# A change to a kernel

A Trainium2 kernel in Tile. Each change is traced through the code before it is run; then its result is given, and at the end why.

## The inputs

From the reference program:

~~~python
kernel_name = 'mk_macaron_d4_jaxref_r8_278f67'
~~~

The reference program's inputs, by name, type and shape:

~~~text
L0_attn_x: float32 [1, 2048, 128]
L0_attn_Wq: float32 [128, 1024]
L0_attn_Wk: float32 [128, 256]
L0_attn_Wv: float32 [128, 256]
L0_attn_Wconv: float32 [1536, 4]
L0_attn_Wa: float32 [128, 16]
L0_attn_Walpha: float32 [128, 16]
L0_attn_Wb: float32 [128, 4]
L0_attn_A_log: float32 [16]
L0_attn_dt_bias: float32 [16]
L0_attn_norm_w: float32 [64]
L0_attn_Wo: float32 [1024, 128]
L0_ffn_router_w: float32 [8, 128]
L0_ffn_router_b: float32 [8]
L0_ffn_expert_w: float32 [8, 128, 128]
L0_ffn_expert_b: float32 [8, 128]
L1_attn_W_in: float32 [128, 384]
L1_attn_b_in: float32 [384]
L1_attn_W_out: float32 [128, 128]
L1_attn_b_out: float32 [128]
L1_ffn_rw1: float32 [128, 128]
L1_ffn_rb1: float32 [128]
L1_ffn_rw2: float32 [128, 8]
L1_ffn_rb2: float32 [8]
L1_ffn_we1: float32 [8, 128, 512]
L1_ffn_be1: float32 [8, 512]
L1_ffn_we2: float32 [8, 512, 128]
L1_ffn_be2: float32 [8, 128]
L2_attn_guidance_trajectories: float32 [64, 128]
L2_ffn_router_gate: float32 [8, 128]
L2_ffn_w_gate: float32 [8, 512, 128]
L2_ffn_router_up: float32 [8, 128]
L2_ffn_w_up: float32 [8, 512, 128]
L2_ffn_router_down: float32 [8, 512]
L2_ffn_w_down: float32 [8, 128, 512]
L3_attn_a: float32 [128]
L3_attn_b: float32 [128]
L3_attn_w_out: float32 [128, 128]
L3_attn_b_out: float32 [128]
L3_ffn_router_w: float32 [128, 16]
L3_ffn_wg_r: float32 [16, 128, 32]
L3_ffn_wu_r: float32 [16, 128, 32]
L3_ffn_wd_r: float32 [16, 32, 128]
L3_ffn_wg_s: float32 [2, 128, 64]
L3_ffn_wu_s: float32 [2, 128, 64]
L3_ffn_wd_s: float32 [2, 64, 128]
~~~

## The kernel

This version passes the check below. Parts that the changes do not touch are left out, as marked.

~~~python
from contextlib import ExitStack
import numpy as np
import concourse.bass as bass
import concourse.tile as tile
from concourse import bass_utils, mybir
from concourse._compat import with_exitstack
F32 = mybir.dt.float32
BF16 = mybir.dt.bfloat16
AF = mybir.ActivationFunctionType
ALU = mybir.AluOpType
AX = mybir.AxisListType
PSUM = bass.MemoryType.PSUM
DRAM = bass.MemoryType.DRAM
P = 128
T = 2048
NT = T // P
# ... lines 17 to 23 stand in the diff
    def __init__(self, ctx, tc, ins):
        self.tc, self.nc, self.ins = tc, tc.nc, ins
        nc = self.nc
        self.cpool = ctx.enter_context(tc.tile_pool(name="const", bufs=1))
        self.xnpool = ctx.enter_context(tc.tile_pool(name="xnpool", bufs=2))
        self.x = self.keep("x", [P, T])
        for b in range(NB):
            nc.sync.dma_start(self.x[:, blk(b)], ins["xT"][:, blk(b)])
        c = self.load("c128", [P, C_END])
        self.vec = self.load("vec", [P, V_END])
        self.row = self.keep("row", [P, R_END])
# ... lines 35 to 43 stand in the diff
            sel8, sel16 = self.load("sel8", [24, 8, P], pool), self.load("sel16", [48, 4, P], pool)
            self.sel8, self.sel16 = self.half("sel8_bf", sel8), self.half("sel16_bf", sel16)
        self.ones = self.keep("ones", [P, P])
        nc.vector.memset(self.ones, 1.0)
        self.avg = self.keep("avg", [P, P])
        nc.vector.memset(self.avg, 1.0 / P)
        self.eps = self.keep("eps", [P, 2])
        nc.vector.memset(self.eps[:, 0:1], 1e-5)
        nc.vector.memset(self.eps[:, 1:2], 1e-6)
    def keep(self, name, shape):
        return self.cpool.tile(shape, F32, tag=name, name=name)
    def half(self, name, src):
        t = self.cpool.tile(list(src.shape), BF16, tag=name, name=name)
        self.nc.vector.tensor_copy(t, src)
        return t
    def load(self, name, shape, pool=None, tag=None):
        t = (pool or self.cpool).tile(shape, F32, tag=tag or name, name=name)
        self.nc.sync.dma_start(t, self.ins[name])
        return t
    def col(self, at):
        return self.vec[:, at : at + 1]
    def layernorm(self):
        nc, tc = self.nc, self.tc
        xn = self.xnpool.tile([P, T], F32, tag="xn", name="xn")
        with tc.tile_pool(name="ln_s", bufs=2) as sp, tc.tile_pool(
            name="ln_p", bufs=3, space=PSUM
        ) as pp:
            var = pp.tile([P, BLK], F32, tag="var", name="ln_var", bufs=1)
            for b in range(NB):
                mean = pp.tile([P, BLK], F32, tag="bc", name="ln_mean")
                nc.tensor.matmul(mean, lhsT=self.avg, rhs=self.x[:, blk(b)], start=True, stop=True)
                nc.vector.tensor_tensor(xn[:, blk(b)], self.x[:, blk(b)], mean, ALU.subtract)
                sq = sp.tile([P, BLK], F32, tag="sq", name="ln_sq")
                nc.scalar.activation(sq, xn[:, blk(b)], AF.Square)
                nc.tensor.matmul(
                    var[32 * b : 32 * b + 32], lhsT=self.avg[:, 0:32], rhs=sq, start=True, stop=True
# ... lines 80 to 84 left out
            for b in range(NB):
                rb = pp.tile([P, BLK], F32, tag="bc", name="ln_rb")
                at = slice(32 * b, 32 * b + 1)
# ... lines 88 to 104 left out
    def router(self, sp, pp, lg, E, mode, bias=None):
# ... lines 106 to 112 left out
        if mode != "top1":
            l2 = sp.tile([P, 4, E], F32, tag="l2", name="rt_l2")
            nc.vector.scalar_tensor_tensor(l2, mask, -BIG, l, ALU.mult, ALU.add)
            _, oh2 = self.first_of_max(sp, l2, E, 2)
# ... lines 117 to 135 left out
        parts = sp.tile([P, 4, 3, E], BF16, tag="parts", name="rt_parts")
# ... lines 137 to 166 left out
    def add_to_x(self, b, y, factor):
        xb = self.x[:, blk(b)]
        self.nc.vector.scalar_tensor_tensor(xb, y, factor, xb, ALU.mult, ALU.add)
def split3(nc, out, src, rest):
    nc.vector.tensor_copy(out[:, 0], src)
    nc.vector.tensor_tensor(rest, src, out[:, 0], ALU.subtract)
    nc.vector.tensor_copy(out[:, 1], rest)
    nc.vector.tensor_tensor(out[:, 2], rest, out[:, 1], ALU.subtract)
def blk(b):
    return slice(b * BLK, (b + 1) * BLK)
def tok(b, i):
    return slice(b * BLK + i * P, b * BLK + (i + 1) * P)
def over(a, n):
    return a.unsqueeze(2).to_broadcast([a.shape[0], a.shape[1], n])
def moe_top1(net, w):
    nc, tc = net.nc, net.tc
    xn = net.layernorm()
    with tc.tile_pool(name="f0_s", bufs=2) as sp, tc.tile_pool(name="f0_p", bufs=2, space=PSUM) as pp:
        def route(b):
            lg = net.logits(pp, lambda i, k: xn[:, tok(b, i)], [w["rw0"]], 8)
            return net.router(sp, pp, lg, 8, "top1", net.row[:, R_RB0 : R_RB0 + 8])
        def experts(b, ct):
            y = pp.tile([P, BLK], F32, tag="y", name="f0_y")
            for e in range(8):
                cb = net.spread(pp, net.sel8[:, e, :], ct)
                xs = sp.tile([P, BLK], F32, tag="xs", name="f0_xs", bufs=3)
                nc.vector.tensor_tensor(xs, xn[:, blk(b)], cb, ALU.mult)
                nc.tensor.matmul(y, lhsT=w["w0"][:, e, :], rhs=xs, start=e == 0, stop=False)
            net.biases(y, w["eb0"], ct)
            net.add_to_x(b, y, 0.5)
        ahead = route(0)
        for b in range(NB):
            ct, ahead = ahead, route(b + 1) if b + 1 < NB else None
            experts(b, ct)
def gated_attention(net, w):
    nc, tc = net.nc, net.tc
# ... lines 203 to 368 stand in the diff
                lo = 64 * (step == 2)
                for h in range(2):
                    nc.tensor.matmul(
                        u_ps[64 * h : 64 * h + 64, :],
                        lhsT=kv[:, i, 2 * p + h, lo : lo + 64],
                        rhs=a[:, h, :],
                        start=True,
                        stop=first,
                        skip_group_check=True,
                    )
                if not first:
# ... lines 380 to 386 stand in the diff
                            skip_group_check=True,
                        )
                u3 = u_ps.rearrange("p (r t) -> p r t", r=4)
                if step < 2:
                    xq = sp.tile([P, 4, P], F32, tag="xq", name="ga_xq", bufs=4)
                    nc.vector.scalar_tensor_tensor(xq, u3, -0.25, qc, ALU.mult, ALU.add)
# ... lines 393 to 480 stand in the diff
    with tc.tile_pool(name="f1_s", bufs=2) as sp, tc.tile_pool(name="f1_p", bufs=2, space=PSUM) as pp:
        def route(b):
            r_ps = pp.tile([P, BLK], F32, tag="sm", name="f1_r_ps")
            nc.tensor.matmul(r_ps, lhsT=w["rw1"], rhs=xn[:, blk(b)], start=True, stop=True)
            r1 = sp.tile([P, BLK], F32, tag="r1", name="f1_r1")
            nc.scalar.activation(r1, r_ps, AF.Silu, bias=net.col(V_RB1))
            lg = net.logits(pp, lambda i, k: r1[:, i * P : (i + 1) * P], [w["rw2"]], 8)
            return net.router(sp, pp, lg, 8, "top2", net.row[:, R_RB2 : R_RB2 + 8])
        def experts(b, ct):
# ... lines 490 to 500 left out
            for e in range(8):
                cb = net.spread(pp, net.sel8[:, e, :], ct)
                h = sp.tile([P, 4, BLK], F32, tag="h", name="f1_h")
                hs = sp.tile([P, 4, BLK], F32, tag="hs", name="f1_hs")
                for c in range(4):
                    h_ps = pp.tile([P, BLK], F32, tag="h", name="f1_h_ps")
                    nc.tensor.matmul(
                        h_ps,
                        lhsT=w["we1"][:, e, c * P : (c + 1) * P],
                        rhs=xn[:, blk(b)],
# ... lines 511 to 513 left out
                    nc.scalar.activation(h[:, c, :], h_ps, AF.Silu, bias=net.col(V_BE1 + 4 * e + c))
# ... lines 515 to 523 left out
        ahead = route(0)
        for b in range(NB):
            ct, ahead = ahead, route(b + 1) if b + 1 < NB else None
            experts(b, ct)
def full_attention(net, w):
    nc, tc = net.nc, net.tc
    xn = net.layernorm()
    scale = 8.0**-0.5
    K, KS, LEAD = 72, 75, 14
    units = [(g, b) for g in range(4) for b in range(NB)]
    with ExitStack() as ctx:
        dp = ctx.enter_context(tc.tile_pool(name="fa_d", bufs=1, space=DRAM))
        kp = ctx.enter_context(tc.tile_pool(name="fa_k", bufs=1))
        sp = ctx.enter_context(tc.tile_pool(name="fa_s", bufs=2))
        pp = ctx.enter_context(tc.tile_pool(name="fa_p", bufs=1, space=PSUM))
        qd = [dp.tile([3, P, BLK], BF16, name=f"fa_qd{b}") for b in range(NB)]
        kd = dp.tile([3, P, T], BF16, name="fa_kd")
# ... lines 541 to 549 left out
        def temp(name):
            return sp.tile([P, BLK], F32, tag="t", name=name, bufs=5)
        def project(s, b):
            ps = narrow("fa_qk_ps")
# ... lines 554 to 560 left out
            parts = sp.tile([P, 3, BLK], BF16, tag="parts", name="fa_parts", bufs=3)
# ... lines 562 to 570 left out
        def load_keys(g):
            ks = sp.tile([KS, 4, T], BF16, tag="ks", name="fa_ks")
            stacks[g] = ks
            for j in range(3):
                rows = kd[j].rearrange("(f h) t -> f (h t)", h=16)[:, 4 * g * T : 4 * (g + 1) * T]
# ... lines 576 to 583 left out
        def load_queries(g, b):
            qs = sp.tile([KS, 4, BLK], BF16, tag="qs", name="fa_qs", bufs=5)
            shifted[g, b] = qs
            rows = qd[b].rearrange("i (f h) t -> (i f) (h t)", h=16)
            rows = rows[:, 4 * g * BLK : 4 * (g + 1) * BLK]
# ... lines 589 to 592 left out
        def values(g):
            v = sp.tile([P, NT, P], F32, tag="v", name="fa_v")
            values_of[g] = v
            for b in range(NB):
                ps = narrow("fa_v_ps").rearrange("p (i c) -> p i c", i=4)
# ... lines 598 to 629 left out
        def shift(qs, nm):
            ps = narrow("fa_m_ps")[0:16, 0:P]
# ... lines 632 to 682 left out
        def output(b):
            dense = lambda d: d[b].rearrange("h (c t) -> (h c) t", t=64)
            rc = sp.tile([P, 64], F32, tag="rc", name="fa_rc")
            nc.sync.dma_start(rc, dense(dd))
            yield
            nc.vector.reciprocal(rc, rc)
            nc.sync.dma_start(dense(dr), rc)
            den = temp("fa_den")
            nc.sync.dma_start(den, dr[b].unsqueeze(1).to_broadcast([16, 8, BLK]))
            yield
            nc.vector.tensor_tensor(den, o_all[:, blk(b)], den, ALU.mult)
            y = narrow("fa_y")
            nc.tensor.matmul(y, lhsT=w["wout1"], rhs=den, start=True, stop=True)
            yield
            xb = net.x[:, blk(b)]
            nc.vector.scalar_tensor_tensor(xb, y, net.col(V_BO), xb, ALU.add, ALU.add)
            yield
# ... lines 700 to 719 left out
        ahead = first_pass()
# ... lines 721 to 743 left out
    xn = net.layernorm()
    with tc.tile_pool(name="f2_s", bufs=2) as sp, tc.tile_pool(name="f2_p", bufs=2, space=PSUM) as pp:
# ... lines 746 to 784 left out
                ms = sp.tile([P, 4, BLK], F32, tag="ms", name="f2_ms")
# ... lines 786 to 796 left out
        ahead, before = route(0), None
# ... lines 798 to 804 left out
def guided_attention(net, w):
    nc, tc = net.nc, net.tc
    xn = net.layernorm()
    with ExitStack() as ctx:
        kp = ctx.enter_context(tc.tile_pool(name="g_k", bufs=1))
        sp = ctx.enter_context(tc.tile_pool(name="g_s", bufs=2))
        pp = ctx.enter_context(tc.tile_pool(name="g_p", bufs=2, space=PSUM))
# ... lines 812 to 835 left out
        def length(out, b):
            sq = sp.tile([P, 4, P], F32, tag="sq", name="g_sq")
# ... lines 838 to 840 left out
        for b in range(NB):
            ps = pp.tile([P, BLK], F32, tag="a", name="g_d_ps")
# ... lines 843 to 868 left out
        nc.scalar.activation(mw, mag, AF.Tanh, scale=2.0)
# ... lines 870 to 872 left out
        for b in range(NB):
            at = slice(4 * b, 4 * b + 4)
# ... lines 875 to 903 left out
        for b in range(NB):
            sums = []
            for name, src in (("num", bl), ("den", mwb)):
                ps = pp.tile([P, BLK], F32, tag=name, name=f"g_{name}")
# ... lines 908 to 929 left out
def moe_glu(net, w):
    nc, tc = net.nc, net.tc
    xn = net.layernorm()
    with tc.tile_pool(name="f3_s", bufs=2) as sp, tc.tile_pool(name="f3_p", bufs=2, space=PSUM) as pp:
# ... lines 934 to 936 left out
        def experts(b, ct):
            y = pp.tile([P, BLK], F32, tag="y", name="f3_y", bufs=1)
            for c in range(5):
                c = (c + 4) % 5
                at = slice(c * P, (c + 1) * P)
                g_ps = pp.tile([P, BLK], F32, tag="g", name="f3_g", bufs=2)
                nc.tensor.matmul(g_ps, lhsT=w["wg3"][:, at], rhs=xn[:, blk(b)], start=True, stop=True)
                u_ps = pp.tile([P, BLK], F32, tag="u", name="f3_u", bufs=1)
                nc.tensor.matmul(u_ps, lhsT=w["wu3"][:, at], rhs=xn[:, blk(b)], start=True, stop=True)
                h = sp.tile([P, BLK], F32, tag="h", name="f3_h", bufs=3)
                nc.scalar.activation(h, g_ps, AF.Silu)
                nc.vector.tensor_tensor(h, h, u_ps, ALU.mult)
                if c < 4:
                    cb = net.spread(pp, net.sel16[:, c, :], ct)
# ... lines 951 to 953 left out
        ahead = route(0)
        for b in range(NB):
            ct, ahead = ahead, route(b + 1) if b + 1 < NB else None
            experts(b, ct)
def ssm(net, w):
    nc, tc = net.nc, net.tc
    xn = net.layernorm()
    with tc.tile_pool(name="ss_s", bufs=2) as sp, tc.tile_pool(name="ss_p", bufs=2, space=PSUM) as pp:
        ah = sp.tile([P, 1], F32, tag="ah", name="ss_ah")
        nc.scalar.activation(ah, net.col(V_A), AF.Tanh)
        rate = sp.tile([P, BLK], F32, tag="rate", name="ss_rate")
        nc.vector.tensor_copy(rate, ah.to_broadcast([P, BLK]))
        y = sp.tile([P, T], F32, tag="y", name="ss_y", bufs=1)
        for b in range(NB):
            bx = sp.tile([P, BLK], F32, tag="bx", name="ss_bx")
            nc.vector.tensor_scalar(bx, xn[:, blk(b)], net.col(V_B), None, ALU.mult)
            start = y[:, b * BLK - 1 : b * BLK] if b else 0.0
            nc.vector.tensor_tensor_scan(y[:, blk(b)], rate, bx, start, ALU.mult, ALU.add)
            o = pp.tile([P, BLK], F32, tag="o", name="ss_o")
            nc.tensor.matmul(o, lhsT=w["wout3"], rhs=y[:, blk(b)], start=True, stop=True)
# ... lines 974 to 982 stand in the diff
    "gt": (64, P),
    "rw3": (P, 16), "wg3": (P, 640), "wu3": (P, 640), "wd3": (P, 5, P), "wout3": (P, P),
}
class Weights(dict):
    def __init__(self, net, pool, names):
        super().__init__()
        self.net, self.pool = net, pool
        for name in names:
            self[name] = net.load(name, list(_SHAPES[name]), pool)
    def parts(self, names):
        with self.net.tc.tile_pool(name="w_parts", bufs=2) as pool:
            for name in names:
                rows, n = _SHAPES[name]
                src = self.net.load(name, [rows, n], pool, tag="src")
                rest = pool.tile([rows, n], F32, tag="rest", name=f"{name}_r")
                self[name] = self.pool.tile([rows, 3, n], BF16, tag=name, name=f"{name}_3")
                split3(self.net.nc, self[name], src, rest)
    def large(self, pool, names):
        for name in names:
            self[name] = self.net.load(name, list(_SHAPES[name]), pool, tag="large")
@with_exitstack
def macaron_kernel(ctx: ExitStack, tc: tile.TileContext, ins, out):
    nc = tc.nc
    net = Net(ctx, tc, ins)
# ... lines 1007 to 1013 stand in the diff
    w.update(Weights(net, small, ["rw1", "rw2"]))
    large = ctx.enter_context(tc.tile_pool(name="w_large", bufs=2))
    w.large(large, ["we1", "we2"])
    rest = ["wqk", "wv1", "wout1", "rg2", "ru2", "rd2", "gt"]
    w.update(Weights(net, small, rest))
    moe_top1(net, w)
    moe_silu(net, w)
    full_attention(net, w)
    late = ctx.enter_context(tc.tile_pool(name="w_late", bufs=1))
    w.update(Weights(net, late, ["wg2", "rw3", "wg3", "wu3", "wd3", "wout3"]))
# ... lines 1024 to 1029 left out
    ssm(net, w)
    moe_glu(net, w)
    for b in range(NB):
        nc.sync.dma_start(out[:, blk(b)], net.x[:, blk(b)])
def _constants():
    f = np.float32
    i = np.arange(P)
# ... lines 1037 to 1043 stand in the diff
        j = d - (s - n)
# ... lines 1045 to 1060 stand in the diff
    out[..., 0:8] = a.reshape(lead + (4, 4, 8))
    return out.reshape(lead + (4, P))
def _layout(t):
    a = {}
    a["xT"] = t["L0_attn_x"][0].T
    a.update(_constants())
    a["rw0"] = t["L0_ffn_router_w"].T
    a["w0"] = t["L0_ffn_expert_w"].transpose(2, 0, 1)
    a["eb0"] = np.concatenate([t["L0_ffn_expert_b"]] * 3)
    heads = lambda m: m.reshape(m.shape[0], 2, 2, 4, 64).transpose(0, 1, 3, 2, 4).reshape(-1, 8, P)
# ... lines 1071 to 1078 stand in the diff
    a["we2"] = t["L1_ffn_we2"].reshape(8, 4, P, P).transpose(2, 0, 1, 3)
    a["be2"] = np.concatenate([t["L1_ffn_be2"]] * 3)
    swap = lambda m: m.reshape(m.shape[:-1] + (16, 8)).swapaxes(-1, -2).reshape(m.shape)
    w_in = t["L1_attn_W_in"].reshape(P, 3, P)
    a["wqk"] = swap(w_in[:, 0:2])
    a["wv1"] = _head_pad(w_in[:, 2])
    a["wout1"] = t["L1_attn_W_out"]
    a["rg2"], a["ru2"] = t["L2_ffn_router_gate"].T, t["L2_ffn_router_up"].T
    a["rd2"] = t["L2_ffn_router_down"].T.reshape(4, P, 8).transpose(1, 0, 2)
    a["wg2"] = t["L2_ffn_w_gate"].transpose(2, 0, 1)
    a["wu2"] = t["L2_ffn_w_up"].transpose(2, 0, 1)
    a["wd2"] = t["L2_ffn_w_down"].transpose(2, 0, 1).reshape(4, P, 8, P).transpose(1, 0, 2, 3)
    a["gt"] = t["L2_attn_guidance_trajectories"]
    a["rw3"] = t["L3_ffn_router_w"]
    both = lambda r, s: np.concatenate(
        [t[r].transpose(1, 0, 2).reshape(P, 512), t[s].transpose(1, 0, 2).reshape(P, P)], axis=1
    )
    a["wg3"] = both("L3_ffn_wg_r", "L3_ffn_wg_s")
    a["wu3"] = both("L3_ffn_wu_r", "L3_ffn_wu_s")
    a["wd3"] = np.concatenate(
        [t["L3_ffn_wd_r"].reshape(4, P, P), t["L3_ffn_wd_s"].reshape(1, P, P)]
    ).transpose(1, 0, 2)
    a["wout3"] = t["L3_attn_w_out"].T
    b_in = t["L1_attn_b_in"].reshape(3, P)
    b_qk = swap(b_in[0:2])
    b_v = _head_pad(b_in[2]).reshape(4, 4, 32)
    b_v[:, :, 8] = 1.0
    cw = t["L0_attn_Wconv"]
    cw = np.concatenate(
        [heads(cw[:1024].T).transpose(1, 2, 0), cw[1024:].reshape(4, P, 4)]
    )
    col = np.zeros((P, V_END), np.float32)
    col[:, V_RB1] = t["L1_ffn_rb1"]
    col[:, V_BE1 : V_BE1 + 32] = t["L1_ffn_be1"].reshape(32, P).T
    col[:, V_BQ] = b_qk[0]
# ... lines 1114 to 1116 left out
    col[:, V_NW] = np.tile(t["L0_attn_norm_w"], 2)
# ... lines 1118 to 1129 left out
    for name, shape in _SHAPES.items():
# ... lines 1131 to 1141 left out
~~~

## The check

Each version is built for the chip and then run in the instruction-level simulator with its race detector on. The run must end, and the outputs must be finite and agree with the reference within bounds. A version can fail by a data race, a semaphore race, a deadlock, NaN or inf, wrong values, a read of memory that it has not written, or a refusal by the build. The simulator fills memory that was never written with NaN and refuses most reads of bytes that still belong to an earlier tile. Tile gives a tile its slot at its first write; tiles of one tag take their slots in the order in which the code first writes them, while other ready work may be reordered; a deadlock over slots is found when the kernel is built. The race detector takes semaphore waits and drains, with what follows from them, as order. Queue order serves between TensorE's matmuls and transposes, except in the row-tile case below; on another engine it does not order a compute instruction's write after an earlier compute instruction's read, whatever the distance. It also counts as data races, when nothing orders them, two engines on one PSUM bank and 32-partition quadrant, reads included; two matmuls from different row tiles of one tiling mode into one bank and quadrant; and two Pool instructions in which different Q7 cores both read or both write the same 16 partitions, the cores being counted from each operand's start partition. A wait on an engine's compute instruction covers its earlier compute instructions. Most reads of SBUF or PSUM bytes last written under another tensor's name are refused, padding included.

## Change 1, to the kernel above

~~~diff
--- before.py
+++ after.py
@@ -17,7 +17,7 @@
 BLK = 512
 NB = T // BLK
 BIG = 3.0e38
-C_ID, C_M, C_U, C_PT, C_SA, C_R8, C_R16, C_END = 0, 128, 256, 384, 768, 896, 904, 920
+C_ID, C_M, C_PT, C_SA, C_R8, C_R16, C_END = 0, 128, 256, 640, 704, 712, 728
 V_RB1, V_BE1, V_BQ, V_BK, V_BO, V_CW, V_NW, V_A, V_B, V_B3, V_END = 0, 1, 33, 34, 35, 36, 84, 85, 86, 87, 88
 R_RB0, R_RB2, R_DT, R_AL, R_BV, R_END = 0, 8, 16, 32, 48, 560
 class Net:
@@ -35,9 +35,8 @@
         nc.sync.dma_start(self.row, ins["row"].partition_broadcast(P))
         self.ident = c[:, C_ID : C_ID + P]
         self.upto = c[:, C_M : C_M + P]
-        self.after = c[:, C_U : C_U + P]
         self.band = c[:, C_PT : C_PT + 3 * P].rearrange("p (k s) -> p k s", k=3)
-        self.sela = c[:, C_SA : C_SA + P].rearrange("p (i r) -> p i r", i=8)
+        self.sela = c[:, C_SA : C_SA + 64].rearrange("p (i r) -> p i r", i=2)
         self.rev = {8: c[:, C_R8 : C_R8 + 8], 16: c[:, C_R16 : C_R16 + 16]}
         self.ident_bf = self.half("ident_bf", self.ident)
         with self.tc.tile_pool(name="sel", bufs=1) as pool:
@@ -203,166 +202,265 @@
     xn = net.layernorm()
     with ExitStack() as ctx:
         kp = ctx.enter_context(tc.tile_pool(name="ga_k", bufs=1))
+        pp = ctx.enter_context(tc.tile_pool(name="ga_p", bufs=2, space=PSUM))
+        def half(name, src):
+            t = kp.tile(list(src.shape), BF16, tag=name, name=f"ga_{name}")
+            nc.vector.tensor_copy(t, src)
+            return t
+        with tc.tile_pool(name="ga_c", bufs=1) as cp:
+            selg = half("selg_h", net.load("selg", [96, 16, P], cp))
+            selo = half("selo_h", net.load("selo", [48, 8, P], cp))
+            selk = half("selk_h", net.load("selk", [12, 2, P], cp))
+            never = half("never_h", net.load("never", [P, P], cp))
         sp = ctx.enter_context(tc.tile_pool(name="ga_s", bufs=2))
-        pp = ctx.enter_context(tc.tile_pool(name="ga_p", bufs=2, space=PSUM))
-        wal = kp.tile([P, 8, 2, 64], F32, tag="wal", name="ga_wal")
-        nc.vector.tensor_copy(
-            wal.rearrange("p i g d -> p (i g) d"), over(w["walpha"], 64)
-        )
         decay = kp.tile([P, 16], F32, tag="decay", name="ga_decay")
         nc.scalar.activation(decay, net.row[:, R_AL : R_AL + 16], AF.Exp)
         nc.vector.tensor_scalar(decay, decay, -1.0, None, ALU.mult)
         halo = kp.tile([P, 12, 3], F32, tag="halo", name="ga_halo")
         nc.vector.memset(halo, 0.0)
         state = kp.tile([P, 2, 4, P], F32, tag="state", name="ga_state")
-        diag = kp.tile([P, 2, 4, 2, P], F32, tag="diag", name="ga_diag")
-        nc.vector.memset(diag.rearrange("p a b c d -> p (a b c d)"), 0.0)
-        def gates(b):
-            z_ps = pp.tile([P, BLK], F32, tag="pj", name="ga_z")[:, 0:80].rearrange(
-                "p (i c) -> p i c", i=4
-            )
+        diags = [
+            [kp.tile([P, 4, 2, P], F32, tag=f"diag{p}{k}", name=f"ga_diag{p}{k}") for k in range(2)]
+            for p in range(2)
+        ]
+        for each in diags:
+            for d in each:
+                nc.gpsimd.memset(d.rearrange("p b c d -> p (b c d)"), 0.0)
+        def temp(name):
+            return sp.tile([P, BLK], F32, tag="t", name=name, bufs=6)
+        def bank(name):
+            return pp.tile([P, BLK], F32, tag="pj", name=name)
+        def rows_of(parts, n, name):
+            ps = pp.tile([P, 2 * BLK], BF16, tag="pj", name=name)
+            for i in range(4):
+                nc.tensor.transpose(ps[0:n, i * P : (i + 1) * P], parts[:, i], net.ident_bf)
+            return ps[0:n, 0:BLK]
+        def small(tag, n):
+            kept = 2 if tag in ("beta", "alpha") else 1
+            return sp.tile([P, 4, n], F32, tag=tag, name=f"ga_{tag}", bufs=kept)
+        def gates(b, out):
+            z_ps = bank("ga_z")[:, 0:144].rearrange("p (i c) -> p i c", i=4)
             for i in range(4):
                 nc.tensor.matmul(
-                    z_ps[:, i, :], lhsT=xn[:, tok(b, i)], rhs=w["wab"], start=True, stop=True
-                )
-            z = sp.tile([P, 4, 16], F32, tag="z", name="ga_zs")
+                    z_ps[:, i, :], lhsT=xn[:, tok(b, i)], rhs=w["wz"], start=True, stop=True
+                )
+            z = small("z", 16)
             dt = net.row[:, R_DT : R_DT + 16].unsqueeze(1).to_broadcast([P, 4, 16])
             nc.vector.tensor_tensor(z, z_ps[:, :, 0:16], dt, ALU.add)
-            y = sp.tile([P, 4, 16], F32, tag="gy", name="ga_y")
+            beta, alpha = small("beta", 4), small("alpha", 16)
+            nc.scalar.activation(beta, z_ps[:, :, 16:20], AF.Sigmoid)
+            nc.scalar.activation(alpha, z_ps[:, :, 20:36], AF.Sigmoid)
+            nc.vector.tensor_scalar(alpha, alpha, 0.125, None, ALU.mult)
+            out["beta"], out["alpha"] = beta, alpha
+            yield
+            y, lu, u, none = small("gy", 16), small("lu", 16), small("u1", 16), small("none", 16)
             nc.vector.scalar_tensor_tensor(y, z, -1.0, z, ALU.mult, ALU.min)
             nc.scalar.activation(y, y, AF.Exp)
-            lu = sp.tile([P, 4, 16], F32, tag="lu", name="ga_lu")
-            u = sp.tile([P, 4, 16], F32, tag="u1", name="ga_u1")
             nc.vector.tensor_scalar(u, y, 1.0, None, ALU.add)
             nc.scalar.activation(lu, u, AF.Ln)
             nc.vector.tensor_scalar(u, u, -1.0, None, ALU.add)
-            none = sp.tile([P, 4, 16], F32, tag="none", name="ga_none")
             nc.vector.tensor_scalar(none, u, 0.0, None, ALU.is_equal)
             nc.vector.tensor_tensor(lu, lu, none, ALU.add)
             nc.vector.tensor_tensor(u, u, none, ALU.add)
             nc.vector.reciprocal(u, u)
             nc.vector.tensor_tensor(lu, lu, y, ALU.mult)
             nc.vector.tensor_tensor(lu, lu, u, ALU.mult)
-            g = sp.tile([P, 4, 16], F32, tag="g", name="ga_g")
+            yield
+            g = small("g", 16)
             nc.vector.scalar_tensor_tensor(g, z, 0.0, lu, ALU.max, ALU.add)
             nc.vector.tensor_tensor(
                 g, g, decay.unsqueeze(1).to_broadcast([P, 4, 16]), ALU.mult
             )
-            beta = sp.tile([P, 4, 4], F32, tag="beta", name="ga_beta")
-            nc.scalar.activation(beta, z_ps[:, :, 16:20], AF.Sigmoid)
-            return g, beta
+            cut = small("cut", 32)
+            nc.vector.tensor_scalar(cut[:, :, 0:16], g, 49152.0, -49152.0, ALU.add, ALU.add)
+            nc.vector.tensor_tensor(cut[:, :, 16:32], g, cut[:, :, 0:16], ALU.subtract)
+            c_ps = bank("ga_c_ps")[:, 0:128].rearrange("p (i c) -> p i c", i=4)
+            for i in range(4):
+                nc.tensor.matmul(
+                    c_ps[:, i, :], lhsT=net.upto, rhs=cut[:, i, :], start=True, stop=True
+                )
+            parts = sp.tile([P, 4, 3, 32], BF16, tag="gparts", name="ga_gparts", bufs=1)
+            split3(nc, parts.rearrange("p i k c -> p k i c"), c_ps, small("g_r", 32))
+            yield
+            ps = rows_of(parts.rearrange("p i k c -> p i (k c)"), 96, "ga_g_ps")
+            plus = sp.tile([96, BLK], BF16, tag="plus", name="ga_plus")
+            minus = sp.tile([96, BLK], BF16, tag="minus", name="ga_minus")
+            nc.scalar.copy(plus, ps)
+            nc.scalar.mul(minus, ps, -1.0)
+            out["plus"], out["minus"] = plus, minus
+            yield
         def conv(b, c, lhsT, out):
-            ps = pp.tile([P, BLK], F32, tag="pj", name="ga_proj")
+            ps = bank("ga_proj")
             nc.tensor.matmul(ps, lhsT=lhsT, rhs=xn[:, blk(b)], start=True, stop=True)
-            pre = sp.tile([P, BLK + 3], F32, tag="pre", name="ga_pre")
+            pre = sp.tile([P, BLK + 3], F32, tag="pre", name="ga_pre", bufs=2)
+            tap = lambda i: net.col(V_CW + 4 * c + i)
+            acc = temp("ga_acc")
             nc.scalar.copy(pre[:, 3:], ps)
-            nc.vector.tensor_copy(pre[:, 0:3], halo[:, c, :])
-            nc.vector.tensor_copy(halo[:, c, :], pre[:, BLK : BLK + 3])
-            acc = sp.tile([P, BLK], F32, tag="acc", name="ga_acc")
-            tap = lambda i: net.col(V_CW + 4 * c + i)
-            nc.vector.tensor_scalar(acc, pre[:, 0:BLK], tap(0), None, ALU.mult)
-            for i in range(1, 4):
+            nc.scalar.activation(acc, ps, AF.Copy, scale=tap(3))
+            nc.gpsimd.tensor_copy(pre[:, 0:3], halo[:, c, :])
+            nc.gpsimd.tensor_copy(halo[:, c, :], pre[:, BLK : BLK + 3])
+            for i in range(3):
                 nc.vector.scalar_tensor_tensor(
                     acc, pre[:, i : i + BLK], tap(i), acc, ALU.mult, ALU.add
                 )
             nc.scalar.activation(out, acc, AF.Silu)
-        def projections(b, beta):
-            q = sp.tile([P, 2, 4, BLK], F32, tag="q", name="ga_q")
+        def turned(src, name):
+            tp = bank(name)
+            for i in range(4):
+                at = slice(i * P, (i + 1) * P)
+                nc.tensor.transpose(tp[:, at], src[:, at], net.ident)
+            return tp.rearrange("p (i g d) -> p i g d", i=4, g=2)
+        def prepare(b, out):
+            yield from gates(b, out)
+            kt = out["kt"] = sp.tile([P, 2, BLK], F32, tag="kt", name="ga_kt")
+            kv = out["kv"] = sp.tile([P, 4, 4, P], F32, tag="kv", name="ga_kv")
+            n = small("kn", 4)
+            for p in range(2):
+                conv(b, 8 + p, w["wk"][:, p, :], kt[:, p, :])
+                yield
+                vt = temp("ga_vt")
+                conv(b, 10 + p, w["wv"][:, p, :], vt)
+                yield
+                keys = kv[:, :, 2 * p : 2 * p + 2, 0:64]
+                nc.scalar.copy(keys, turned(kt[:, p, :], "ga_ktp"))
+                nc.vector.tensor_tensor(
+                    kv[:, :, 2 * p : 2 * p + 2, 64:128],
+                    turned(vt, "ga_vtp"),
+                    out["beta"][:, :, 2 * p : 2 * p + 2].unsqueeze(3).to_broadcast([P, 4, 2, 64]),
+                    ALU.mult,
+                )
+                sq = temp("ga_ksq").rearrange("p (i g d) -> p i g d", i=4, g=2)
+                nc.scalar.activation(sq, keys, AF.Square)
+                nc.vector.tensor_reduce(n[:, :, 2 * p : 2 * p + 2], sq, AX.X, ALU.add)
+                yield
+            kr = small("kr", 4)
+            nc.vector.tensor_scalar(n, n, 1e-34, None, ALU.max)
+            nc.scalar.activation(n, n, AF.Sqrt)
+            nc.vector.tensor_scalar(n, n, 1e-6, None, ALU.add)
+            nc.vector.reciprocal(kr, n)
+            parts = sp.tile([P, 4, 3, 4], BF16, tag="kparts", name="ga_kparts", bufs=1)
+            split3(nc, parts.rearrange("p i k c -> p k i c"), kr, small("k_r", 4))
+            ps = rows_of(parts.rearrange("p i k c -> p i (k c)"), 12, "ga_kr_ps")
+            rows = sp.tile([12, BLK], BF16, tag="krows", name="ga_krows", bufs=1)
+            nc.scalar.copy(rows, ps)
+            yield
+            for p in range(2):
+                kb = bank("ga_kb")
+                nc.tensor.matmul(kb, lhsT=selk[:, p, :], rhs=rows, start=True, stop=True)
+                nc.vector.tensor_tensor(kt[:, p, :], kt[:, p, :], kb, ALU.mult)
+                keys = kv[:, :, 2 * p : 2 * p + 2, 0:64]
+                nc.vector.tensor_tensor(
+                    keys,
+                    keys,
+                    kr[:, :, 2 * p : 2 * p + 2].unsqueeze(3).to_broadcast([P, 4, 2, 64]),
+                    ALU.mult,
+                )
+                yield
+            q = out["q"] = sp.tile([P, 2, 4, BLK], F32, tag="q", name="ga_q")
             for i in range(8):
                 conv(b, i, w["wq"][:, i, :], q[:, i // 4, i % 4, :])
-            kt = sp.tile([P, 2, BLK], F32, tag="kt", name="ga_kt")
-            kv = sp.tile([P, 4, 4, P], F32, tag="kv", name="ga_kv")
-            n_ps = pp.tile([P, BLK], F32, tag="pj", name="ga_kn")
-            for p in range(2):
-                conv(b, 8 + p, w["wk"][:, p, :], kt[:, p, :])
-            for p in range(2):
-                sq = sp.tile([P, BLK], F32, tag="sq", name="ga_ksq")
-                nc.scalar.activation(sq, kt[:, p, :], AF.Square)
-                nc.tensor.matmul(
-                    n_ps[0:16, :], lhsT=net.sela[:, p, :], rhs=sq, start=p == 0, stop=p == 1
-                )
-            kn = sp.tile([16, BLK], F32, tag="kn", name="ga_knorm", bufs=1)
-            nc.vector.tensor_scalar(kn, n_ps[0:16, :], 1e-34, None, ALU.max)
-            nc.scalar.activation(kn, kn, AF.Sqrt)
-            nc.vector.tensor_scalar(kn, kn, 1e-6, None, ALU.add)
-            kr = sp.tile([16, BLK], F32, tag="kr", name="ga_kr", bufs=1)
-            nc.vector.reciprocal(kr, kn)
-            for p in range(2):
-                kb = pp.tile([P, BLK], F32, tag="pj", name="ga_kb")
-                nc.tensor.matmul(kb, lhsT=w["selb"][:, p, :], rhs=kr, start=True, stop=True)
-                nc.vector.tensor_tensor(kt[:, p, :], kt[:, p, :], kb, ALU.mult)
-                tp = pp.tile([P, BLK], F32, tag="pj", name="ga_ktp")
-                for i in range(4):
-                    at = slice(i * P, (i + 1) * P)
-                    nc.tensor.transpose(tp[:, at], kt[:, p, at], net.ident)
-                nc.scalar.copy(
-                    kv[:, :, 2 * p : 2 * p + 2, 0:64],
-                    tp.rearrange("p (i g d) -> p i g d", i=4, g=2),
-                )
-            for p in range(2):
-                vt = sp.tile([P, BLK], F32, tag="vt", name="ga_vt", bufs=1)
-                conv(b, 10 + p, w["wv"][:, p, :], vt)
-                tp = pp.tile([P, BLK], F32, tag="pj", name="ga_vtp")
-                for i in range(4):
-                    at = slice(i * P, (i + 1) * P)
-                    nc.tensor.transpose(tp[:, at], vt[:, at], net.ident)
-                nc.vector.tensor_tensor(
-                    kv[:, :, 2 * p : 2 * p + 2, 64:128],
-                    tp.rearrange("p (i g d) -> p i g d", i=4, g=2),
-                    beta[:, :, 2 * p : 2 * p + 2].unsqueeze(3).to_broadcast([P, 4, 2, 64]),
-                    ALU.mult,
-                )
-            return q, kt, kv
-        def chunk(b, i, p, q, kt, kv, g):
+                yield
+        def chunk(b, i, p, made):
             first, last = (b, i) == (0, 0), (b, i) == (NB - 1, 3)
+            q, kt, kv, plus, minus = (made[k] for k in ("q", "kt", "kv", "plus", "minus"))
             at = slice(i * P, (i + 1) * P)
             qc = q[:, p, :, at]
-            gv = sp.tile([P, 8, P], F32, tag="gv", name="ga_gv")
-            nc.gpsimd.tensor_tensor(
-                gv,
-                net.upto.unsqueeze(1).to_broadcast([P, 8, P]),
-                over(g[:, i, 8 * p : 8 * p + 8], P),
-                ALU.mult,
-            )
-            gv2 = gv.rearrange("p (g r) t -> p g (r t)", g=2)
+            now, then = diags[p][(4 * b + i) % 2], diags[p][(4 * b + i + 1) % 2]
+            head = lambda h, r: 8 * p + 4 * h + r
             d_ps = pp.tile([P, 2, BLK], F32, tag="ds", name="ga_d")
             for h in range(2):
-                nc.tensor.matmul(d_ps[:, h, :], lhsT=net.after, rhs=gv2[:, h, :], start=True, stop=True)
+                bank_h = d_ps[:, h, :].rearrange("p (r t) -> p r t", r=4)
+                nc.tensor.matmul(
+                    bank_h,
+                    lhsT=net.ident_bf,
+                    rhs=never.unsqueeze(1).to_broadcast([P, 4, P]),
+                    start=True,
+                    stop=False,
+                    skip_group_check=True,
+                )
+                nc.tensor.matmul(
+                    bank_h,
+                    lhsT=minus[:, at],
+                    rhs=selg[:, head(h, 0) : head(h, 4), :],
+                    start=False,
+                    stop=False,
+                    skip_group_check=True,
+                )
+                for r in range(4):
+                    nc.tensor.matmul(
+                        bank_h[:, r, :],
+                        lhsT=selg[:, head(h, r), :],
+                        rhs=plus[:, at],
+                        start=False,
+                        stop=r == 3,
+                        skip_group_check=True,
+                    )
             e = sp.tile([P, 2, 4, P], F32, tag="e", name="ga_e", bufs=3)
             e2 = e.rearrange("p g r t -> p g (r t)")
             nc.scalar.activation(e2, d_ps, AF.Exp)
-            e3 = e.rearrange("p g r t -> p (g r) t")
-            nc.gpsimd.tensor_tensor(
-                e3, e3, net.upto.unsqueeze(1).to_broadcast([P, 8, P]), ALU.mult
-            )
             g_ps = pp.tile([P, BLK], F32, tag="u", name="ga_gs")
-            for h in range(2):
-                nc.tensor.matmul(
-                    g_ps[64 * h : 64 * h + 64, :],
-                    lhsT=net.ones[:, 0:64],
-                    rhs=gv2[:, h, :],
-                    start=True,
-                    stop=True,
-                )
+            for r in range(4):
+                for h in range(2):
+                    nc.tensor.matmul(
+                        g_ps[64 * h : 64 * h + 64, r * P : (r + 1) * P],
+                        lhsT=selg[:, head(h, r), 0:64],
+                        rhs=plus[:, at],
+                        start=True,
+                        stop=True,
+                    )
             eg = sp.tile([P, 4, P], F32, tag="eg", name="ga_eg", bufs=4)
             nc.scalar.activation(eg.rearrange("p r t -> p (r t)"), g_ps, AF.Exp)
             yield
+            if not last:
+                kd = sp.tile([P, 2, 4, 64], F32, tag="kd", name="ga_kd")
+                nc.vector.tensor_tensor(
+                    kd,
+                    kv[:, i, 2 * p : 2 * p + 2, 0:64].unsqueeze(2).to_broadcast([P, 2, 4, 64]),
+                    e[:, :, :, P - 1 : P].to_broadcast([P, 2, 4, 64]),
+                    ALU.mult,
+                )
+                h_ps = pp.tile([P, BLK], F32, tag="u", name="ga_h")
+                for r in range(4):
+                    for h in range(2):
+                        nc.tensor.matmul(
+                            h_ps[64 * h : 64 * h + 64, r * P : (r + 1) * P],
+                            lhsT=kd[:, h, r, :],
+                            rhs=kv[:, i, 2 * p + h, :],
+                            start=True,
+                            stop=True,
+                        )
+                h3 = h_ps.rearrange("p (r c) -> p r c", r=4)
+                st = state[:, p]
+                if first:
+                    nc.vector.tensor_copy(st, h3)
+                else:
+                    for r in range(4):
+                        nc.vector.scalar_tensor_tensor(
+                            st[:, r, :], st[:, r, :], eg[:, r, P - 1 : P], h3[:, r, :], ALU.mult, ALU.add
+                        )
+                for h in range(2):
+                    part = slice(64 * h, 64 * h + 64)
+                    nc.scalar.copy(
+                        then[part, :, :, part],
+                        st[part].rearrange("p r (c d) -> p r c d", c=2),
+                    )
+                yield
             xq = qc
             for step in range(3):
                 s_ps = pp.tile([P, 2, BLK], F32, tag="ds", name="ga_s")
                 for h in range(2):
-                    half = slice(64 * h, 64 * h + 64)
+                    part = slice(64 * h, 64 * h + 64)
                     nc.tensor.matmul(
                         s_ps[:, h, :].rearrange("p (r t) -> p r t", r=4),
-                        lhsT=kt[half, p, at],
-                        rhs=xq[half],
+                        lhsT=kt[part, p, at],
+                        rhs=xq[part],
                         start=True,
                         stop=True,
                     )
                 if not first:
-                    xe = sp.tile([P, 4, P], F32, tag="xe", name="ga_xe")
+                    xe = sp.tile([P, 4, P], F32, tag="xe", name="ga_xe", bufs=3)
                     nc.vector.tensor_tensor(xe, xq, eg, ALU.mult)
-                a = sp.tile([P, 2, BLK], F32, tag="a", name="ga_a")
+                a = sp.tile([P, 2, BLK], F32, tag="a", name="ga_a", bufs=2)
                 nc.vector.tensor_tensor(a, s_ps, e2, ALU.mult)
                 yield
                 u_ps = pp.tile([P, BLK], F32, tag="u", name="ga_u")
@@ -380,7 +478,7 @@
                     for r in range(4):
                         nc.tensor.matmul(
                             u_ps[:, r * P : (r + 1) * P],
-                            lhsT=diag[:, p, r, int(step == 2), :],
+                            lhsT=now[:, r, int(step == 2), :],
                             rhs=xe[:, r, :],
                             start=False,
                             stop=r == 3,
@@ -393,88 +491,75 @@
                 else:
                     nc.scalar.copy(qc, u3)
                 yield
-            if last:
-                return
-            kd = sp.tile([P, 8, 64], F32, tag="kd", name="ga_kd")
-            for h in range(2):
-                nc.gpsimd.tensor_tensor(
-                    kd[:, 4 * h : 4 * h + 4, :],
-                    kv[:, i, 2 * p + h, 0:64].unsqueeze(1).to_broadcast([P, 4, 64]),
-                    e[:, h, :, P - 1 : P].to_broadcast([P, 4, 64]),
-                    ALU.mult,
-                )
-            h_ps = pp.tile([P, BLK], F32, tag="u", name="ga_h")
-            for h in range(2):
+        def output(b, made):
+            q, alpha = made["q"], made["alpha"]
+            m_ps = bank("ga_ms")
+            for p in range(2):
                 for r in range(4):
+                    sq = temp("ga_osq")
+                    nc.scalar.activation(sq, q[:, p, r, :], AF.Square)
                     nc.tensor.matmul(
-                        h_ps[64 * h : 64 * h + 64, r * P : (r + 1) * P],
-                        lhsT=kd[:, 4 * h + r, :],
-                        rhs=kv[:, i, 2 * p + h, :],
-                        start=True,
-                        stop=True,
+                        m_ps[32 * r : 32 * r + 32, :],
+                        lhsT=net.sela[:, p, :],
+                        rhs=sq,
+                        start=p == 0,
+                        stop=p == 1,
+                        skip_group_check=True,
                     )
-            h3 = h_ps.rearrange("p (r c) -> p r c", r=4)
-            st = state[:, p]
-            if first:
-                nc.vector.tensor_copy(st, h3)
-            else:
-                nc.vector.tensor_tensor(
-                    st, st, eg[:, :, P - 1 : P].to_broadcast([P, 4, P]), ALU.mult
-                )
-                nc.vector.tensor_tensor(st, st, h3, ALU.add)
-            for h in range(2):
-                half = slice(64 * h, 64 * h + 64)
-                nc.scalar.copy(
-                    diag[half, p, :, :, half],
-                    st[half].rearrange("p r (c d) -> p r c d", c=2),
-                )
-        def output(b, q):
-            m_ps = pp.tile([P, BLK], F32, tag="u", name="ga_ms")
-            for i in range(8):
-                o = q[:, i // 4, i % 4, :]
-                al_ps = pp.tile([P, BLK], F32, tag="pj", name="ga_al")
-                nc.tensor.matmul(
-                    al_ps,
-                    lhsT=wal[:, i].rearrange("p g d -> p (g d)"),
-                    rhs=xn[:, blk(b)],
-                    start=True,
-                    stop=True,
-                )
-                al = sp.tile([P, BLK], F32, tag="al", name="ga_als")
-                nc.scalar.activation(al, al_ps, AF.Sigmoid)
-                nc.vector.scalar_tensor_tensor(o, o, 0.125, al, ALU.mult, ALU.mult)
-                sq = sp.tile([P, BLK], F32, tag="sq", name="ga_osq")
-                nc.scalar.activation(sq, o, AF.Square)
-                nc.tensor.matmul(
-                    m_ps[0:16, :], lhsT=net.sela[:, i, :], rhs=sq, start=i == 0, stop=i == 7
-                )
-            ms = sp.tile([16, BLK], F32, tag="kn", name="ga_rms", bufs=1)
-            nc.scalar.activation(ms, m_ps[0:16, :], AF.Sqrt, bias=net.eps[0:16, 1:2], scale=1.0 / 64)
-            mr = sp.tile([16, BLK], F32, tag="kr", name="ga_rrms", bufs=1)
-            nc.vector.reciprocal(mr, ms)
+                yield
+            ms = temp("ga_mss")
+            nc.scalar.copy(ms, m_ps)
+            yield
+            t_ps = bank("ga_t_ps")
+            for i in range(4):
+                nc.tensor.transpose(t_ps[:, i * P : (i + 1) * P], ms[:, i * P : (i + 1) * P], net.ident)
+            f = small("f", 16)
+            nc.vector.tensor_tensor(f, alpha, alpha, ALU.mult)
+            f4 = f.rearrange("p i (r c) -> p i r c", r=4)
+            nc.vector.tensor_tensor(
+                f4, f4, t_ps.rearrange("p (i r c) -> p i r c", i=4, r=4)[:, :, :, 0:4], ALU.mult
+            )
+            nc.scalar.activation(f, f, AF.Sqrt, bias=net.eps[:, 1:2])
+            nc.vector.reciprocal(f, f)
+            nc.vector.tensor_tensor(f, f, alpha, ALU.mult)
+            parts = sp.tile([P, 4, 3, 16], BF16, tag="fparts", name="ga_fparts", bufs=1)
+            split3(nc, parts.rearrange("p i k c -> p k i c"), f, small("f_r", 16))
+            yield
+            ps = rows_of(parts.rearrange("p i k c -> p i (k c)"), 48, "ga_f_ps")
+            rows = sp.tile([48, BLK], BF16, tag="frows", name="ga_frows", bufs=1)
+            nc.scalar.copy(rows, ps)
+            yield
             y = pp.tile([P, BLK], F32, tag="u", name="ga_y")
             for i in range(8):
-                rb = pp.tile([P, BLK], F32, tag="pj", name="ga_rb")
-                nc.tensor.matmul(rb, lhsT=w["selb"][:, i, :], rhs=mr, start=True, stop=True)
-                on = sp.tile([P, BLK], F32, tag="al", name="ga_on")
+                rb = bank("ga_rb")
+                nc.tensor.matmul(rb, lhsT=selo[:, i, :], rhs=rows, start=True, stop=True)
+                on = temp("ga_on")
                 nc.vector.scalar_tensor_tensor(
                     on, q[:, i // 4, i % 4, :], net.col(V_NW), rb, ALU.mult, ALU.mult
                 )
                 nc.tensor.matmul(y, lhsT=w["wo"][:, i, :], rhs=on, start=i == 0, stop=i == 7)
+                if i % 4 == 3:
+                    yield
             nc.vector.tensor_tensor(net.x[:, blk(b)], y, net.x[:, blk(b)], ALU.add)
-        def prepare(b):
-            g, beta = gates(b)
-            return g, projections(b, beta)
-        ahead = prepare(0)
+        made = [{} for _ in range(NB)]
+        for _ in prepare(0, made[0]):
+            pass
         for b in range(NB):
-            (g, (q, kt, kv)), ahead = ahead, None
-            for i in range(4):
-                both = [chunk(b, i, p, q, kt, kv, g) for p in range(2)]
-                while both:
-                    both = [s for s in both if next(s, both) is not both]
-            if b + 1 < NB:
-                ahead = prepare(b + 1)
-            output(b, q)
+            todo = [chunk(b, i, p, made[b]) for i in range(4) for p in range(2)]
+            beside = [output(b - 1, made[b - 1])] if b else []
+            beside += [prepare(b + 1, made[b + 1])] if b + 1 < NB else []
+            beside = (step for each in beside for step in each)
+            active = []
+            while todo or active:
+                if todo and len(active) < 4:
+                    active.append(todo.pop(0))
+                active = [s for s in active if next(s, active) is not active]
+                next(beside, None)
+                next(beside, None)
+            for _ in beside:
+                pass
+        for _ in output(NB - 1, made[NB - 1]):
+            pass
 def moe_silu(net, w):
     nc, tc = net.nc, net.tc
     xn = net.layernorm()
@@ -974,9 +1059,9 @@
             xb = net.x[:, blk(b)]
             nc.vector.scalar_tensor_tensor(xb, o, net.col(V_B3), xb, ALU.add, ALU.add)
 _SHAPES = {
-    "xT": (P, T), "c128": (P, C_END), "sel8": (24, 8, P), "selb": (16, 8, P), "sel16": (48, 4, P), "vec": (P, V_END), "row": (R_END,),
+    "xT": (P, T), "c128": (P, C_END), "sel8": (24, 8, P), "selg": (96, 16, P), "selo": (48, 8, P), "selk": (12, 2, P), "never": (P, P), "sel16": (48, 4, P), "vec": (P, V_END), "row": (R_END,),
     "rw0": (P, 8), "w0": (P, 8, P), "eb0": (24, P),
-    "wq": (P, 8, P), "wk": (P, 2, P), "wv": (P, 2, P), "wab": (P, 20), "walpha": (P, 16), "wo": (P, 8, P),
+    "wq": (P, 8, P), "wk": (P, 2, P), "wv": (P, 2, P), "wz": (P, 36), "wo": (P, 8, P),
     "rw1": (P, P), "rw2": (P, 8), "we1": (P, 8, 512), "we2": (P, 8, 4, P), "be2": (24, P),
     "wqk": (P, 2, P), "wv1": (P, 4, P), "wout1": (P, P),
     "rg2": (P, 8), "ru2": (P, 8), "rd2": (P, 4, 8), "wg2": (P, 8, 512), "wu2": (P, 8, 512), "wd2": (P, 4, 8, P),
@@ -1007,7 +1092,7 @@
     w = Weights(net, net.cpool, ["rw0", "w0"])
     w.parts(["eb0", "be2"])
     with tc.tile_pool(name="w_l0", bufs=1) as wp:
-        w0 = Weights(net, wp, ["wab", "walpha", "selb", "wq", "wk", "wv", "wo"])
+        w0 = Weights(net, wp, ["wz", "wq", "wk", "wv", "wo"])
         moe_top1(net, w)
         gated_attention(net, w0)
     small = ctx.enter_context(tc.tile_pool(name="w_small", bufs=1))
@@ -1037,7 +1122,6 @@
     c = np.zeros((P, C_END), f)
     c[:, C_ID : C_ID + P] = np.eye(P)
     c[:, C_M : C_M + P] = i[:, None] <= i[None, :]
-    c[:, C_U : C_U + P] = i[:, None] > i[None, :]
     for k, (first, shift) in enumerate(((True, 0), (False, 0), (False, P))):
         d, s = i[:, None] - shift, i[None, :]
         n = np.minimum(s, 8) if first else np.full_like(s, 8)
@@ -1045,16 +1129,23 @@
         lin = np.where(n > 1, f(0.1) + f(0.9) * j.astype(f) / np.maximum(n - 1, 1).astype(f), f(0.1))
         c[:, C_PT + k * P : C_PT + (k + 1) * P] = np.where((j >= 0) & (d < s), lin, 0.0)
     half = i // 64
-    for k in range(8):
-        c[:, C_SA + 16 * k : C_SA + 16 * k + 16] = np.arange(16)[None, :] == 2 * k + half[:, None]
+    for k in range(2):
+        at = C_SA + 32 * k
+        c[:, at : at + 32] = (np.arange(32)[None, :] == 2 * k + half[:, None]) / 64
     c[:, C_R8 : C_R8 + 8] = 8 - np.arange(8)
     c[:, C_R16 : C_R16 + 16] = 16 - np.arange(16)
     r, k = np.arange(16)[:, None, None], np.arange(8)[None, :, None]
-    selb = (r == 2 * k + half).astype(f)
+    selg = np.broadcast_to(r == np.arange(16)[None, :, None], (16, 16, P)).astype(f)
+    selo = (r == 4 * (k % 4) + 2 * (k // 4) + half).astype(f)
+    selk = (r[:4] == 2 * k[:, :2] + half).astype(f)
+    never = np.where(i[:, None] > i[None, :], -1e30, 0.0)
     sel8 = (r[:8] == k + 0 * i).astype(f)
     sel16 = (r == 4 * k[:, :4] + i // 32).astype(f)
     thrice = lambda a: np.concatenate([a] * 3)
-    return {"c128": c, "selb": selb, "sel8": thrice(sel8), "sel16": thrice(sel16)}
+    return {
+        "c128": c, "sel8": thrice(sel8), "sel16": thrice(sel16), "selo": thrice(selo),
+        "selk": thrice(selk), "selg": np.concatenate([selg] * 6), "never": never.astype(f),
+    }
 def _head_pad(a):
     lead = a.shape[:-1]
     out = np.zeros(lead + (4, 4, 32), a.dtype)
@@ -1071,8 +1162,8 @@
     a["wq"] = heads(t["L0_attn_Wq"])
     a["wk"] = t["L0_attn_Wk"].reshape(P, 2, P)
     a["wv"] = t["L0_attn_Wv"].reshape(P, 2, P)
-    a["wab"] = np.concatenate([t["L0_attn_Wa"], t["L0_attn_Wb"]], axis=1)
-    a["walpha"] = t["L0_attn_Walpha"].reshape(P, 2, 2, 4).transpose(0, 1, 3, 2).reshape(P, 16)
+    walpha = t["L0_attn_Walpha"].reshape(P, 2, 2, 4).transpose(0, 3, 1, 2).reshape(P, 16)
+    a["wz"] = np.concatenate([t["L0_attn_Wa"], t["L0_attn_Wb"], walpha], axis=1)
     a["wo"] = heads(t["L0_attn_Wo"].T).transpose(2, 1, 0)
     a["rw1"], a["rw2"] = t["L1_ffn_rw1"], t["L1_ffn_rw2"]
     a["we1"] = t["L1_ffn_we1"].transpose(1, 0, 2)
~~~

### Trace

1. Hunks in order.
- Constant columns: `C_U` goes, `C_SA` shrinks to 64 columns, `C_END` becomes 728.
- `Net`: `after` goes, `sela` becomes `[P, 2, 32]`.
- `gated_attention` head: pool `ga_c`; bf16 `selg`, `selo`, `selk`, `never`; four `diags` tiles; tags `t` (6 slots) and `pj`.
- `gates`: cumulative sums through `net.upto`, split into bf16 rows `plus` and `minus`.
- `conv`, `prepare`: now generators; halo copies move to Pool.
- `chunk`: `d_ps` built by accumulation, state update moved ahead of the steps, `now`/`then` tiles.
- `output`: quadrant sums, transposes, bf16 rows.
- Driver: up to four active chunks, with `output(b-1)` then `prepare(b+1)` beside them.
- `_SHAPES`, weights and host constants follow.

2. Do the constant columns still tile? 256+384=640, 640+64=704, 704+8=712, 712+16=728. They do.

3. PSUM in `ga_p`: `pj` takes 2 banks, `ds` takes 2 tiles of 2 banks, `u` takes 2 banks, 8 in all. The bf16 tile in `rows_of`, `[P, 2 * BLK]`, is 2 KiB per partition, one bank.

4. Does the new `d_ps` equal the old one? Formerly it was the sum of g over j < s <= t. Now `never` adds -1e30 where j > t, `minus` against `selg` gives -C_j, and `selg` against `plus` gives C_t. Row order in `parts` is 32k + 16·(high or low) + head, and `np.concatenate([selg] * 6)` repeats 16 heads six times, 96 rows. Only the `never` matmul has `start=True`, over the whole bank, so the rest accumulate. The value is the same, and exp of -1e30 gives 0 as the mask did.

5. Does `output` index heads consistently? `walpha` after `transpose(0, 3, 1, 2)` has index 4r+2p+g; `t_ps` sliced to `0:4` in each group of 32 gives 4r + (2p+g); `selo` tests `4 * (k % 4) + 2 * (k // 4) + half` with k = 4p+r. All three agree. The four 32-row outputs of `m_ps` lie in different quadrants, and the Trainium skill's PSUM page limits the clearing of written bits to the quadrants written, so `start=p == 0` in one leaves the others alone.

6. Lifetimes beside the chunks: `beside` is one chained generator, so `output(b-1)` is exhausted before `prepare(b+1)` begins. `q` and `alpha` of block b-1 are therefore finished before block b+1 takes their slot of two. `m_ps` stays open over yields in `pj`, but chunks use no `pj`, so it blocks nobody.

7. Now the driver. A chunk's segments, cut at its yields: segment 1 makes `e` and `eg`; segment 2 makes `kd`, `h_ps`, the state and `then`; segments 3, 5, 7 make `s_ps` and `a`; segments 4, 6, 8 make `u_ps`; the ninth `next` ends it. `if todo and len(active) < 4: active.append(todo.pop(0))` starts one per round: c0 in round 1, c1 in 2, c2 in 3, c3 in 4.

8. Are there enough slots for four chunks? `eg` has `bufs=4`, which suffices. `e` is `tag="e", name="ga_e", bufs=3`. It is written in segment 1 and last read by `nc.vector.tensor_tensor(a, s_ps, e2, ALU.mult)` at step 2, in segment 7.
- c0 holds it through rounds 1 to 7, c1 through 2 to 8, c2 through 3 to 9.
- c3 writes its `e` in round 4, as the fourth tile of three slots.
- The earliest release is that of c0, after its segment 7 in round 7.

So the exp of c3 must wait for the last `a` of c0. This is only a stall if c0 can reach that line without c3.

9. Can c0 reach it? Write out tag `u` (two slots, first writes in code order). Round 4 has c0's `u_ps` of step 0, c2's `h_ps` and c3's `g_ps`. Round 5 has c1's `u_ps` and then c3's `h_ps`. Round 6 has c0's `u_ps` of step 1.
- c3's `h_ps` comes from `lhsT=kd[:, h, r, :]`.
- `kd` reads `e[:, :, :, P - 1 : P]` of c3, which has no slot yet.
- c0's round 6 `u_ps` is first written after c3's round 5 `h_ps` in the order of that tag.
- c0's step 1 `u_ps` feeds `xq`, which feeds the step 2 `s_ps`, and then the `a` that ends c0's `e`.

The circle is: c3's `e` waits for c0's round 7 `a`, that waits for c0's round 6 `u_ps`, that waits in its tag for c3's `h_ps`, that waits for `kd`, and that for c3's `e`.

10. Is there a second witness? Tag `a` has `bufs=2` and the order c0 (round 3), c1 (4), c0 and c2 (5), c1 and c3 (6), c0 (7). The `a` of c3 in round 6 reads its `e2`, yet it stands ahead of the round 7 `a` of c0 that frees the slot. The same circle closes without `u`.

11. Could c1 or c2 release an `e` sooner? Their segment 7 lies in rounds 8 and 9, behind the same places in both tags, so no. Could reordering help? Other ready work may move, but first writes within one tag may not. None of c0 to c3 is the last chunk, so every one of them has the `h_ps` segment, and the circle occurs in block 0 on any schedule.

12. Another place: `diags` has two tiles for each p. For n = 4b+i, chunk n reads `diags[p][n % 2]` in segments 4, 6 and 8. Chunk n+1 writes `then`, `diags[p][(n + 2) % 2]`, the same tile, in its segment 2. Take c4 (n=2) starting in round 10 and c6 (n=3) starting in round 12. c4 reads in rounds 13, 15 and 17, and c6 writes in round 13, after c4's first read. Steps 1 and 2 of c4 would use the state after chunk 3 instead of that before chunk 2, which is finite but wrong. c0 escapes since `first` skips the read.

13. Weighing: the wrong state of step 12 would show only in a run. The slot circle of steps 8 to 10 arises in block 0 on every schedule and is met while the build allots slots, so it comes first. The forecast is a deadlock over the three `e` slots with four active chunks.

Verdict before the run: it deadlocks (chance of passing: 3 in 100).

### Result

The version deadlocked.

~~~text
DeadlockException: Deadlock detected!
Tile ga_f_2986 (needed by I-2987, InstTensorTensor from kernel.py::517) is waiting for a slot of tag 'f' of pool 'ga_s' (bufs=1); all of that tag's slots are held by ga_f_1914.
Tile ga_e_1108 (needed by I-1109, InstActivation from kernel.py::400) is waiting for a slot of tag 'e' of pool 'ga_s' (bufs=3); all of that tag's slots are held by ga_e_1027, ga_e_889, ga_e_956.
Tile ga_s_1229 (needed by I-1230, InstMatmult from kernel.py::453) is waiting for a slot of tag 'ds' of pool 'ga_p' (bufs=2); all of that tag's slots are held by ga_d_1095, ga_s_1215.
Tile ga_a_1218 (needed by I-1219, InstTensorTensor from kernel.py::464) is waiting for a slot of tag 'a' of pool 'ga_s' (bufs=2); all of that tag's slots are held by ga_a_1151, ga_a_1163.
If the tiles on a line above must be live at the same time, raise bufs= for their tag or give some of them another tag.
  line 1229, in kernel: with tile.TileContext(nc) as tc:
~~~

## Trying a fix

Steps 8 to 10 found this: `ga_e_1108`, needed by I-1109, is c3's `e`; `ga_e_889`, `ga_e_956` and `ga_e_1027` fill `bufs=3`, and `ga_a_1218` waits over its two slots. `len(active) < 4` set it off. Admitting two also mends step 12, which a fourth `e` slot would not.

~~~diff
--- before.py
+++ after.py
@@ -552,5 +552,5 @@
             active = []
             while todo or active:
-                if todo and len(active) < 4:
+                if todo and len(active) < 2:
                     active.append(todo.pop(0))
                 active = [s for s in active if next(s, active) is not active]
~~~

Two active chunks hold two of the three `e` slots, and program order needs no more slots than any printed tag has. A chunk with the same p starts only after its predecessor ends, so `then` never overwrites a state still to be read. `output` and `prepare` still run beside the chunks. No space is added. The risk left is a fault elsewhere in the large change, such as a numeric slip that the deadlock hid. Chance of passing: 85 in 100.

The patched version passed the check.

The run confirms that a limit of two removes the deadlock with three `e` slots, and the outputs agree with the reference; the patched version was not run on a chip. The patch cures the fault. It gives up the overlap of successive chunks of one p, but keeps `output` and `prepare` beside the chunks. The step 12 overwrite never ran unpatched, so its cure rests on the round count, not on a run of its own.

## Why change 1 failed

The rule comes from the check's terms: tiles of one tag are first written in code order, so none of a tag's slots is ever freed if, for each of them, the use that frees it, or a tile that this use needs, stands in its tag's order behind a tile that cannot be written before the tile that waits for a slot. Before the change `e` had the same `bufs=3`, but the list `both` ran only two chunks side by side and finished them before the next pair began.

On a chip. The build stops while the instructions are being ordered, so no program exists and nothing reaches a chip.

The trace in hindsight. Steps 8 to 10 decided it: three `e` slots against four open chunks, with the freeing `a` behind the fourth chunk's own tiles in tags `u` and `a`. The message confirms the `e` wait and its three holders; it lists `a`, `ds` and `f` as waiting too, but not `u`.

One item of step 1 is false: `conv` has no `yield` and stays a plain function, and it is `gates`, `prepare` and `output` that become generators. No later step rests on it.

Step 12's second fault was not run, since the build stopped first. Recounted, it holds: c4 reads in rounds 13, 15 and 17 and c6 writes the same tile in round 13. The patched version lacks it, because a chunk of one p starts only after the one before it has ended: c0 ends in round 9 and c2 starts in round 10. The equivalence arguments of steps 4 and 5 agree with the patched version's run, whose outputs match the reference within bounds.

To carry over. When a change raises the number of generators run side by side, compare each tag's `bufs` with the number of its tiles live at once, and check whether the use that frees a slot, or a tile that it needs, stands in its tag behind a tile that itself needs the waiting one. Tiles of the waiting generator that do not need it, and whose freeing use does not need it either, such as c3's `g_ps`, close no circle. Count hand-rotated buffers such as `diags` against the same overlap.
